# A change to a kernel

A Trainium2 kernel in Tile for eight cores. Each change is traced through the code before it is run; then its result is given, and at the end why.

## The inputs

From the reference program:

~~~python
kernel_name = 'mk_sandwich_d1_jaxref_r8_7ac624'
~~~

The reference program's inputs, by name, type and shape, before any split over the cores:

~~~text
L0_attn_hidden_states: bfloat16 [4, 256, 512]
L0_attn_Wq: bfloat16 [4096, 512]
L0_attn_Wk_down: bfloat16 [256, 512]
L0_attn_Wv_down: bfloat16 [256, 512]
L0_attn_Wk_up: bfloat16 [1024, 256]
L0_attn_Wv_up: bfloat16 [1024, 256]
L0_attn_Wo: bfloat16 [512, 4096]
L0_ffn_gate_w: bfloat16 [16, 512]
L0_ffn_w_gate_up: bfloat16 [16, 256, 512]
L0_ffn_w_down: bfloat16 [16, 512, 128]
L0_ffn_shared_w_gate_up: bfloat16 [1024, 512]
L0_ffn_shared_w_down: bfloat16 [512, 512]
~~~

## The kernel

This version passes the check below.

~~~python
from contextlib import ExitStack
from concourse import mybir
import concourse.bass as bass
from concourse.masks import make_identity
from concourse.libnrt import PhysicalAddress, get_dma_mask_from_physical, logical_to_physical_core_id
BF = mybir.dt.bfloat16
F32 = mybir.dt.float32
ALU = mybir.AluOpType
ACTF = mybir.ActivationFunctionType
AX = mybir.AxisListType
EPS = 1e-5
SCALE = 1.0 / (128.0 ** 0.5)
ALL8 = [list(range(8))]
def input_shard_spec():
    return {
        "L0_attn_hidden_states": (("core_a", "core_b"), None, None),
        "L0_attn_Wq": ("hbm", None),
        "L0_attn_Wk_up": ("hbm", None),
        "L0_attn_Wv_up": ("hbm", None),
        "L0_attn_Wo": (None, "hbm"),
    }
def phys_of(arm, rank):
    return logical_to_physical_core_id(arm.logical - arm.logical % 8 + rank, arm.node_id_4)
def n_engines(arm, src, dst):
    return bin(get_dma_mask_from_physical(phys_of(arm, src) % 128, phys_of(arm, dst))).count("1")
def route(arm, dst_rank):
    phys = phys_of(arm, dst_rank)
    pa = PhysicalAddress.from_phys(phys, node_id=arm.node_id_4)
    return dict(pid=pa.pnc, routing_id=pa.rid, dma_engine_mask=get_dma_mask_from_physical(int(arm) % 128, phys))
def kernel(tc, ins, outs):
    nc = tc.nc
    x = ins["L0_attn_hidden_states"]
    wq, wkd, wvd = ins["L0_attn_Wq"], ins["L0_attn_Wk_down"], ins["L0_attn_Wv_down"]
    wku, wvu, wo = ins["L0_attn_Wk_up"], ins["L0_attn_Wv_up"], ins["L0_attn_Wo"]
    gw, wgu, wdn = ins["L0_ffn_gate_w"], ins["L0_ffn_w_gate_up"], ins["L0_ffn_w_down"]
    sgu, sdn = ins["L0_ffn_shared_w_gate_up"], ins["L0_ffn_shared_w_down"]
    out = outs[0]
    with tc.sbuf_pool(name="const", bufs=1) as cp, tc.sbuf_pool(name="wts", bufs=1) as wp, \
            tc.sbuf_pool(name="act", bufs=1) as ap, tc.sbuf_pool(name="work", bufs=3) as kp, ExitStack() as stack:
        x_sb = [ap.tile([128, 512], BF, name=f"x_sb{c}") for c in range(2)]
        nc.sync.dma_start(out=x_sb[0][:], in_=x[0, 0:128, :])
        nc.sync.dma_start(out=x_sb[1][:], in_=x[0, 128:256, :])
        wkdT = wp.tile([128, 4, 256], BF, name="wkdT")
        wvdT = wp.tile([128, 4, 256], BF, name="wvdT")
        nc.sync.dma_start_transpose(out=wkdT[:], in_=wkd[:, :])
        nc.sync.dma_start_transpose(out=wvdT[:], in_=wvd[:, :])
        wkuT = wp.tile([128, 2, 512], BF, name="wkuT")
        wvuT = wp.tile([128, 2, 512], BF, name="wvuT")
        wqT = [wp.tile([128, 4, 512], BF, name=f"wqT{g}") for g in range(4)]
        woT = [wp.tile([128, 4, 512], BF, name=f"woT{g}") for g in range(4)]
        nc.sync.dma_start_transpose(out=wqT[0][:], in_=wq[0:512, :])
        nc.sync.dma_start_transpose(out=wkuT[:], in_=wku[:, :])
        nc.sync.dma_start_transpose(out=wvuT[:], in_=wvu[:, :])
        for g in range(1, 4):
            nc.sync.dma_start_transpose(out=wqT[g][:], in_=wq[g * 512:(g + 1) * 512, :])
            nc.sync.dma_start_transpose(out=woT[g - 1][:], in_=wo[:, (g - 1) * 512:g * 512])
        nc.sync.dma_start_transpose(out=woT[3][:], in_=wo[:, 1536:2048])
        gwT = wp.tile([128, 4, 16], BF, name="gwT")
        nc.sync.dma_start_transpose(out=gwT[:], in_=gw[:, :])
        sguT = wp.tile([128, 4, 1024], BF, name="sguT")
        nc.sync.dma_start_transpose(out=sguT[:], in_=sgu[:, :])
        sdnT = wp.tile([128, 4, 512], BF, name="sdnT")
        nc.sync.dma_start_transpose(out=sdnT[:], in_=sdn[:, :])
        wguT, wdnT = [], []
        wgu_f = wgu.rearrange("e i h -> (e i) h")
        wdn_f = wdn.rearrange("e h i -> (e h) i")
        LATE = 4
        NWARM = 20
        def load_ffn(n):
            t = wp.tile([128, 4, 512], BF, name=f"wguT{n}")
            nc.sync.dma_start_transpose(out=t[:], in_=wgu_f[n * 512:(n + 1) * 512, :])
            wguT.append(t)
            t = wp.tile([128, 1, 1024], BF, name=f"wdnT{n}")
            nc.sync.dma_start_transpose(out=t[:], in_=wdn_f[n * 1024:(n + 1) * 1024, :])
            wdnT.append(t)
        for n in range(LATE):
            load_ffn(n)
        x_own = ap.tile([128, 512], BF, name="x_own")
        ident = cp.tile([128, 128], BF, name="ident")
        make_identity(nc, ident[:])
        mask = cp.tile([128, 256], F32, name="mask")
        nc.gpsimd.memset(mask[:], 0.0)
        nc.gpsimd.affine_select(out=mask[:, 128:256], in_=mask[:, 128:256], compare_op=ALU.is_ge, fill=-1e9,
                                base=0, pattern=[[-1, 128]], channel_multiplier=1)
        iota16 = cp.tile([128, 16], F32, name="iota16")
        nc.gpsimd.iota(out=iota16[:], pattern=[[1, 16]], base=0, channel_multiplier=0,
                       allow_small_or_imprecise_dtypes=True)
        gath = [ap.tile([128, 8, 256], BF, name=f"gath{c}") for c in range(2)]
        for c in range(2):
            nc.gpsimd.memset(gath[c][:], 0.0)
        epsb = cp.tile([128, 1], F32, name="epsb")
        nc.vector.memset(epsb[:], EPS)
        zeros = cp.tile([128, 512], BF, name="zeros")
        nc.vector.memset(zeros[:], 0.0)
        scr = cp.tile([128, 3], F32, name="scr")
        nc.scalar.activation(out=scr[:, 2:3], in_=epsb[:], func=ACTF.Sqrt)
        own = nc.partition_id() % 2
        nc.scalar.dma_start(out=x_own[:], in_=x[0, bass.ds(own * 128, 128), :])
        def rstd_of(mv, n, tag):
            sd = kp.tile([128, n], F32, name="sd", tag="sd" + tag)
            rs = kp.tile([128, n], F32, name="rs", tag="rs" + tag)
            nc.scalar.activation(out=sd[:], in_=mv, func=ACTF.Sqrt, bias=epsb[:])
            nc.vector.reciprocal(out=rs[:], in_=sd[:])
            return rs
        ET = mybir.EngineType
        yp = stack.enter_context(tc.psum_pool(name="ys", bufs=1))
        with tc.psum_pool(name="ps", bufs=1) as pp, \
                tc.manual_schedule(engines={ET.PE, ET.DVE, ET.Activation, ET.Pool}):
            y_oth = yp.tile([128, 512], F32, name="y_oth", tag="y_oth")
            y_own = yp.tile([128, 512], F32, name="y_own", tag="y_own")
            side = {0: (1 - own, y_oth), 1: (own, y_own)}
            def warm(n):
                wps = pp.tile([128, 512], F32, name="wps", tag="mm", bufs=4)
                for _ in range(n):
                    nc.tensor.matmul(wps[:], lhsT=zeros[:, 0:128], rhs=zeros[:], start=True, stop=True)
            warm(7)
            st = kp.tile([128, 2, 6], F32, name="x_st")
            mv = kp.tile([128, 2, 2], F32, name="x_mv")
            sd = [kp.tile([128, 1], F32, name="x_sd", bufs=2) for c in range(2)]
            rs = [kp.tile([128, 1], F32, name="x_rs", bufs=2) for c in range(2)]
            xn = [kp.tile([128, 512], BF, name="xn", bufs=2) for c in range(2)]
            xT = ap.tile([128, 4, 256], BF, name="xT")
            def x_stats(c):
                nc.vector.bn_stats(out=st[:, c, :], in_=x_sb[c][:])
                nc.vector.bn_aggr(out=mv[:, c, :], in_=st[:, c, :])
                nc.scalar.activation(out=sd[c][:], in_=mv[:, c, 1:2], func=ACTF.Sqrt, bias=epsb[:])
            def x_norm(c):
                nc.vector.reciprocal(out=rs[c][:], in_=sd[c][:])
                nc.vector.tensor_scalar(out=xn[c][:], in0=x_sb[c][:], scalar1=mv[:, c, 0:1], scalar2=rs[c][:],
                                        op0=ALU.subtract, op1=ALU.mult)
                tp = pp.tile([128, 4, 128], BF, name="tp", tag="mm", bufs=4)
                for k in range(4):
                    nc.tensor.transpose(tp[:, k, :], xn[c][:, k * 128:(k + 1) * 128], ident[:])
                eng = nc.vector.tensor_copy if c else nc.scalar.copy
                eng(out=xT[:, :, c * 128:(c + 1) * 128], in_=tp[:])
            x_stats(0)
            x_stats(1)
            x_norm(0)
            x_norm(1)
            nc.scalar.activation(out=scr[:, 0:1], in_=epsb[:], func=ACTF.Exp)
            xc = ap.tile([128, 512], F32, name="xc")
            mx = mv[:, bass.ds(own, 1), 0:1].rearrange("p a b -> p (a b)")
            vx = mv[:, bass.ds(own, 1), 1:2].rearrange("p a b -> p (a b)")
            mxs = ap.tile([128, 1], F32, name="mxs")
            vxs = ap.tile([128, 1], F32, name="vxs")
            nc.gpsimd.tensor_copy(out=mxs[:], in_=mx)
            nc.gpsimd.tensor_copy(out=vxs[:], in_=vx)
            nc.gpsimd.tensor_scalar(out=xc[:], in0=x_own[:], scalar1=mxs[:], scalar2=None, op0=ALU.subtract)
            cmpT = ap.tile([128, 4, 8, 32], BF, name="cmpT")
            xTv = xT[:].rearrange("p k (m jh jp) -> p k jp jh m", jh=4, jp=2)
            for half in range(2):
                lat = pp.tile([128, 4, 4, 32], F32, name="lat", tag="mm", bufs=4)
                for hq in range(4):
                    hk = half * 4 + hq
                    for k in range(4):
                        for q in range(4):
                            jp, w = q // 2, q % 2
                            wd = wvdT if w else wkdT
                            nc.tensor.matmul(lat[q * 32:(q + 1) * 32, :, hq, :],
                                             lhsT=wd[:, k, hk * 32:(hk + 1) * 32],
                                             rhs=xTv[:, k, jp], start=(k == 0), stop=(k == 3),
                                             tile_position=(0, q * 32))
                eng = nc.scalar.copy if half else nc.vector.tensor_copy
                eng(out=cmpT[:, :, half * 4:half * 4 + 4, :], in_=lat[:])
            kT = ap.tile([128, 4, 256], BF, name="kT")
            v_sb = ap.tile([128, 2, 512], BF, name="v_sb")
            def k_up(hp):
                kps = pp.tile([128, 2, 256], F32, name="kps", tag="mm", bufs=4)
                for i in range(2):
                    h = hp * 2 + i
                    for c in range(2):
                        nc.tensor.matmul(kps[:, i, :], lhsT=wkuT[:, c, h * 128:(h + 1) * 128],
                                         rhs=cmpT[:, c].rearrange("p a b -> p (a b)"), start=(c == 0), stop=(c == 1))
                nc.vector.tensor_copy(out=kT[:, hp * 2:hp * 2 + 2, :], in_=kps[:])
            def v_up(s):
                vps = pp.tile([128, 512], F32, name="vps", tag="mm", bufs=4)
                for c in range(2):
                    nc.tensor.matmul(vps[:], lhsT=cmpT[:, 2 + c, s * 4:s * 4 + 4, :].rearrange("p a b -> p (a b)"),
                                     rhs=wvuT[:, c, :], start=(c == 0), stop=(c == 1))
                nc.scalar.copy(out=v_sb[:, s, :], in_=vps[:])
            qT, P, PT, oT, sums, nmax, sm = {}, {}, {}, {}, {}, {}, {}
            def Q(g, hp):
                if hp == 0:
                    qT[g] = kp.tile([128, 2, 4, 128], BF, name="qT", bufs=3)
                qps = pp.tile([128, 2, 256], F32, name="qps", tag="mm", bufs=4)
                for i in range(2):
                    h = hp * 2 + i
                    for k in range(4):
                        nc.tensor.matmul(qps[:, i, :], lhsT=wqT[g][:, k, h * 128:(h + 1) * 128], rhs=xT[:, k, :],
                                         start=(k == 0), stop=(k == 3))
                eng = nc.vector.tensor_copy if hp and g else nc.scalar.copy
                eng(out=qT[g][:, :, hp * 2:hp * 2 + 2, :].rearrange("p c i t -> p i c t"),
                    in_=qps[:].rearrange("p i (c t) -> p i c t", c=2))
            def S(g, c, b):
                n = 128 * (c + 1)
                per = 4 // (c + 1)
                if b == 0:
                    P[g, c] = kp.tile([128, 4, n], BF, name="P", tag=f"P{c}", bufs=2)
                    sums[g, c] = kp.tile([128, 4], F32, name="sums", tag="sums", bufs=4)
                    nmax[g, c] = kp.tile([128, 4], F32, name="nmax", tag="nmax", bufs=4)
                sps = pp.tile([128, per, n], F32, name="sps", tag="s", bufs=2)
                for i in range(per):
                    nc.tensor.matmul(sps[:, i, :], lhsT=qT[g][:, c, b * per + i, :], rhs=kT[:, g, 0:n],
                                     start=True, stop=True)
                sm[g, c, b] = kp.tile([128, per, n], F32, name="sm", tag="sm", bufs=4)
                for i in range(per):
                    h = b * per + i
                    nc.vector.tensor_tensor_reduce(out=sm[g, c, b][:, i, :], in0=sps[:, i, :], in1=mask[:, 256 - n:256],
                                                   scale=-SCALE, scalar=3.0e38, op0=ALU.add, op1=ALU.min,
                                                   accum_out=nmax[g, c][:, h:h + 1])
            def E(g, c, b):
                per = 4 // (c + 1)
                for i in range(per):
                    h = b * per + i
                    nc.scalar.activation(out=P[g, c][:, h, :], in_=sm[g, c, b][:, i, :], func=ACTF.Exp, scale=-1.0,
                                         bias=nmax[g, c][:, h:h + 1], accum_out=sums[g, c][:, h:h + 1])
            def N(g, c):
                rec = kp.tile([128, 4], F32, name="rec", tag="rec", bufs=4)
                nc.vector.reciprocal(out=rec[:], in_=sums[g, c][:])
                for h in range(4):
                    nc.vector.tensor_scalar(out=P[g, c][:, h, :], in0=P[g, c][:, h, :], scalar1=rec[:, h:h + 1],
                                      scalar2=None, op0=ALU.mult)
            def T(g, c, s):
                if s == 0:
                    PT[g, c] = kp.tile([128, c + 1, 512], BF, name="PT", tag=f"PT{c}", bufs=2)
                pt = pp.tile([128, 4, 128], BF, name="pt", tag="mm", bufs=4)
                for h in range(4):
                    nc.tensor.transpose(pt[:, h, :], P[g, c][:, h, s * 128:(s + 1) * 128], ident[:])
                eng = nc.scalar.copy if s == 1 else nc.vector.tensor_copy
                eng(out=PT[g, c][:, s, :], in_=pt[:].rearrange("p h t -> p (h t)"))
            def PV(g, c):
                ops = pp.tile([128, 512], F32, name="ops", tag="mm", bufs=4)
                for s in range(c + 1):
                    nc.tensor.matmul(ops[:], lhsT=v_sb[:, s, g * 128:(g + 1) * 128], rhs=PT[g, c][:, s, :],
                                     start=(s == 0), stop=(s == c))
                if c == 0:
                    oT[g] = kp.tile([128, 2, 512], BF, name="oT", tag="oT", bufs=2)
                eng = nc.vector.tensor_copy if c else nc.scalar.copy
                eng(out=oT[g][:, c, :], in_=ops[:])
            def W(g, o):
                c, acc = side[o]
                for h in range(4):
                    nc.tensor.matmul(acc[:], lhsT=oT[g][:, bass.ds(c, 1), h * 128:(h + 1) * 128].rearrange("p o t -> p (o t)"),
                                     rhs=woT[g][:, h, :], start=(g == 0 and h == 0), stop=(o == 0 and g == 3 and h == 3))
            Q(0, 0)
            k_up(0)
            Q(0, 1)
            v_up(0)
            S(0, 0, 0)
            S(0, 1, 0)
            E(0, 0, 0)
            E(0, 1, 0)
            Q(1, 0)
            S(0, 1, 1)
            E(0, 1, 1)
            k_up(1)
            N(0, 0)
            v_up(1)
            Q(1, 1)
            N(0, 1)
            S(1, 0, 0)
            S(1, 1, 0)
            E(1, 0, 0)
            Q(2, 0)
            S(1, 1, 1)
            E(1, 1, 0)
            N(1, 0)
            T(0, 0, 0)
            T(0, 1, 0)
            E(1, 1, 1)
            T(0, 1, 1)
            Q(2, 1)
            PV(0, 0)
            PV(0, 1)
            N(1, 1)
            for g in (1, 2):
                S(g + 1, 0, 0)
                S(g + 1, 1, 0)
                E(g + 1, 0, 0)
                E(g + 1, 1, 0)
                if g == 1:
                    Q(3, 0)
                S(g + 1, 1, 1)
                W(g - 1, 0)
                N(g + 1, 0)
                T(g, 0, 0)
                T(g, 1, 0)
                E(g + 1, 1, 1)
                T(g, 1, 1)
                N(g + 1, 1)
                if g == 1:
                    Q(3, 1)
                else:
                    W(1, 1)
                PV(g, 0)
                PV(g, 1)
                if g == 1:
                    W(0, 1)
            W(2, 0)
            T(3, 0, 0)
            T(3, 1, 0)
            T(3, 1, 1)
            PV(3, 0)
            PV(3, 1)
            W(2, 1)
            W(3, 0)
            got = ap.tile([128, 512], BF, name="got")
            nc.vector.memset(got[:, 0:2], 0.0)
            y_sb = ap.tile([128, 512], BF, name="y_sb")
            nc.scalar.copy(out=y_sb[:], in_=y_oth[:])
            W(3, 1)
            warm(NWARM)
        with tc.collective(replica_groups=ALL8, shared_outs=[got[:]], sems=1, alternate_barrier_sems=True) as cc:
            (recv,) = cc.sems
            for arm in tc.SwitchCoreId([mybir.EngineType.Pool], n=256):
                r = arm.logical % 8
                kw = route(arm, r ^ 1)
                assert bin(kw["dma_engine_mask"]).count("1") == 16
                cc.remote_dma(got[:], y_sb[:], remote_sem=recv, **kw)
            cc.wait_inc(recv, 16, acquire=[got[:]])
        for n in range(LATE, 8):
            load_ffn(n)
        with tc.psum_pool(name="ps2", bufs=1) as pp:
            nc.tensor.matmul(y_own[:], lhsT=ident[:], rhs=got[:], start=False, stop=True)
            z = y_own
            stz = kp.tile([128, 6], F32, name="stz", tag="st1")
            mvz = kp.tile([128, 2], F32, name="mvz")
            cov = kp.tile([128, 1], F32, name="cov")
            zx = ap.tile([128, 512], F32, name="zx")
            nc.vector.bn_stats(out=stz[:], in_=z[:])
            nc.vector.bn_aggr(out=mvz[:], in_=stz[:])
            sdz = kp.tile([128, 1], F32, name="sdz")
            rsz = kp.tile([128, 1], F32, name="rsz")
            nc.scalar.activation(out=sdz[:], in_=mvz[:, 1:2], func=ACTF.Sqrt, bias=epsb[:])
            nc.vector.tensor_tensor_reduce(out=zx[:], in0=z[:], in1=xc[:], scale=2.0 / 512, scalar=0.0, op0=ALU.mult,
                                           op1=ALU.add, accum_out=cov[:])
            nc.vector.reciprocal(out=rsz[:], in_=sdz[:])
            u = kp.tile([128, 1], F32, name="u")
            v1 = kp.tile([128, 1], F32, name="v1")
            nc.vector.scalar_tensor_tensor(out=u[:], in0=mvz[:, 1:2], scalar=rsz[:], in1=cov[:], op0=ALU.mult, op1=ALU.add)
            nc.vector.scalar_tensor_tensor(out=v1[:], in0=u[:], scalar=rsz[:], in1=vxs[:], op0=ALU.mult, op1=ALU.add)
            sd1 = kp.tile([128, 1], F32, name="sd1")
            rs1 = kp.tile([128, 1], F32, name="rs1")
            nc.scalar.activation(out=sd1[:], in_=v1[:], func=ACTF.Sqrt, bias=epsb[:])
            x1 = ap.tile([128, 512], F32, name="x1")
            nc.vector.scalar_tensor_tensor(out=x1[:], in0=z[:], scalar=rsz[:], in1=xc[:], op0=ALU.mult, op1=ALU.add)
            m1 = kp.tile([128, 1], F32, name="m1")
            nc.gpsimd.tensor_mul(out=m1[:], in0=mvz[:, 0:1], in1=rsz[:])
            nc.vector.reciprocal(out=rs1[:], in_=sd1[:])
            hn = [ap.tile([128, 256], BF, name=f"hn{c}") for c in range(2)]
            for c in range(2):
                nc.vector.tensor_scalar(out=hn[c][:], in0=x1[:, c * 256:(c + 1) * 256], scalar1=m1[:],
                                        scalar2=rs1[:], op0=ALU.subtract, op1=ALU.mult)
            nc.scalar.activation(out=scr[:, 1:2], in_=rs1[:], func=ACTF.Silu)
            shz = ap.tile([128, 1], F32, name="shz")
            nc.gpsimd.tensor_sub(out=shz[:], in0=m1[:], in1=mxs[:])
            nc.gpsimd.tensor_scalar(out=x1[:], in0=x1[:], scalar1=shz[:], scalar2=None, op0=ALU.subtract)
            hT = [ap.tile([128, 2, 128], BF, name=f"hT{c}") for c in range(2)]
            for c in range(2):
                tp = pp.tile([128, 2, 128], BF, name="tp2", tag="tp", bufs=2)
                for k in range(2):
                    nc.tensor.transpose(tp[:, k, :], hn[c][:, k * 128:(k + 1) * 128], ident[:])
                (nc.vector.tensor_copy if c else nc.scalar.copy)(out=hT[c][:], in_=tp[:])
            lg = pp.tile([128, 16], F32, name="lg", tag="lg")
            for k in range(4):
                nc.tensor.matmul(lg[:], lhsT=hT[k // 2][:, k % 2, :], rhs=gwT[:, k, :], start=(k == 0), stop=(k == 3))
            lgs = ap.tile([128, 16], F32, name="lgs")
            nc.vector.tensor_copy(out=lgs[:], in_=lg[:])
            m8 = ap.tile([128, 8], F32, name="m8")
            i8 = ap.tile([128, 8], mybir.dt.uint32, name="i8")
            nc.vector.max(out=m8[:], in_=lgs[:])
            nc.vector.max_index(out=i8[:], in_max=m8[:], in_values=lgs[:])
            i8f = ap.tile([128, 2], F32, name="i8f")
            nc.vector.tensor_copy(out=i8f[:], in_=i8[:, 0:2])
            dlt = ap.tile([128, 1], F32, name="dlt")
            nc.vector.tensor_sub(out=dlt[:], in0=m8[:, 0:1], in1=m8[:, 1:2])
            th = ap.tile([128, 1], F32, name="th")
            nc.scalar.activation(out=th[:], in_=dlt[:], func=ACTF.Tanh, scale=0.5)
            c12 = ap.tile([128, 2], F32, name="c12")
            nc.vector.tensor_scalar(out=c12[:, 0:1], in0=th[:], scalar1=0.5, scalar2=0.5, op0=ALU.mult, op1=ALU.add)
            nc.vector.tensor_scalar(out=c12[:, 1:2], in0=th[:], scalar1=-0.5, scalar2=0.5, op0=ALU.mult, op1=ALU.add)
            cmb = ap.tile([128, 16], F32, name="cmb")
            cm2 = ap.tile([128, 16], F32, name="cm2")
            nc.vector.tensor_scalar(out=cmb[:], in0=iota16[:], scalar1=i8f[:, 0:1], scalar2=c12[:, 0:1],
                                    op0=ALU.is_equal, op1=ALU.mult)
            nc.vector.tensor_scalar(out=cm2[:], in0=iota16[:], scalar1=i8f[:, 1:2], scalar2=c12[:, 1:2],
                                    op0=ALU.is_equal, op1=ALU.mult)
            nc.vector.tensor_add(out=cmb[:], in0=cmb[:], in1=cm2[:])
            y2 = yp.tile([128, 512], F32, name="y2", tag="y_oth")
            n_dn = [0]
            def down(act, w_list):
                nb = len(w_list)
                tpa = pp.tile([128, nb, 128], BF, name="tpa", tag="tp", bufs=2)
                for b in range(nb):
                    nc.tensor.transpose(tpa[:, b, :], act[:, b * 128:(b + 1) * 128], ident[:])
                aT = kp.tile([128, nb, 128], BF, name="aT", tag="aT")
                nc.vector.tensor_copy(out=aT[:], in_=tpa[:])
                for b in range(nb):
                    nc.tensor.matmul(y2[:], lhsT=aT[:, b, :], rhs=w_list[b], start=(n_dn[0] == 0), stop=(n_dn[0] == 19))
                    n_dn[0] += 1
            gps = pp.tile([128, 512], F32, name="gps", tag="gu", bufs=3)
            ups = pp.tile([128, 512], F32, name="ups", tag="gu", bufs=3)
            for k in range(4):
                nc.tensor.matmul(gps[:], lhsT=hT[k // 2][:, k % 2, :], rhs=sguT[:, k, 0:512], start=(k == 0), stop=(k == 3))
            for k in range(4):
                nc.tensor.matmul(ups[:], lhsT=hT[k // 2][:, k % 2, :], rhs=sguT[:, k, 512:1024], start=(k == 0), stop=(k == 3))
            ssl = kp.tile([128, 512], BF, name="ssl")
            nc.scalar.activation(out=ssl[:], in_=gps[:], func=ACTF.Silu)
            sact = kp.tile([128, 512], BF, name="sact")
            nc.vector.tensor_tensor(out=sact[:], in0=ups[:], in1=ssl[:], op=ALU.mult)
            down(sact, [sdnT[:, b, :] for b in range(4)])
            for n in range(8):
                gu = pp.tile([128, 2, 2, 128], F32, name="gu", tag="gu", bufs=3)
                for k in range(4):
                    nc.tensor.matmul(gu[:].rearrange("p a b c -> p (a b c)"), lhsT=hT[k // 2][:, k % 2, :], rhs=wguT[n][:, k, :],
                                     start=(k == 0), stop=(k == 3))
                sl = kp.tile([128, 2, 128], BF, name="sl")
                nc.scalar.activation(out=sl[:], in_=gu[:, :, 0, :], func=ACTF.Silu)
                act = kp.tile([128, 256], BF, name="act")
                for i in range(2):
                    e = 2 * n + i
                    nc.vector.scalar_tensor_tensor(out=act[:, i * 128:(i + 1) * 128], in0=gu[:, i, 1, :],
                                                   scalar=cmb[:, e:e + 1], in1=sl[:, i, :], op0=ALU.mult, op1=ALU.mult)
                down(act, [wdnT[n][:, 0, i * 512:(i + 1) * 512] for i in range(2)])
            stf = kp.tile([128, 6], F32, name="stf", tag="st1")
            mvf = kp.tile([128, 2], F32, name="mvf")
            nc.vector.bn_stats(out=stf[:], in_=y2[:])
            nc.vector.bn_aggr(out=mvf[:], in_=stf[:])
            nmf = kp.tile([128, 1], F32, name="nmf")
            nc.vector.tensor_scalar(out=nmf[:], in0=mvf[:, 0:1], scalar1=-1.0, scalar2=None, op0=ALU.mult)
            rsf = rstd_of(mvf[:, 1:2], 1, "f")
            cen = [ap.tile([128, 256], F32, name=f"cen{c}") for c in range(2)]
            res = [ap.tile([128, 256], BF, name=f"res{c}") for c in range(2)]
            nc.vector.tensor_scalar(out=cen[0][:], in0=y2[:, 0:256], scalar1=nmf[:], scalar2=None, op0=ALU.add)
            nc.scalar.activation(out=cen[1][:], in_=y2[:, 256:512], func=ACTF.Identity, bias=nmf[:])
            for c in range(2):
                nc.vector.scalar_tensor_tensor(out=res[c][:], in0=cen[c][:], scalar=rsf[:],
                                               in1=x1[:, c * 256:(c + 1) * 256], op0=ALU.mult, op1=ALU.add)
        outv = out.rearrange("b (j p) d -> p (b j) d", p=128)
        with tc.collective(replica_groups=ALL8, shared_outs=[g_[:] for g_ in gath], sems=2, alternate_barrier_sems=True) as cc:
            for arm in tc.SwitchCoreId([mybir.EngineType.Pool], n=256):
                r = arm.logical % 8
                if r:
                    for c in range(2):
                        cc.remote_dma(gath[c][:, r, :], res[c][:], remote_sem=cc.sems[c], **route(arm, 0))
                else:
                    cc.wait_entry_barrier(synchronizes=[g_[:] for g_ in gath])
                    for c in range(2):
                        cc.wait_inc(cc.sems[c], sum(n_engines(arm, s, 0) for s in range(1, 8)), acquire=[gath[c][:]])
        for c in range(2):
            cs = slice(c * 256, (c + 1) * 256)
            nc.scalar.dma_start(out=outv[:, 0, cs], in_=res[c][:])
            nc.sync.dma_start(out=outv[:, 1:8, cs], in_=gath[c][:, 1:8, :])
~~~

## The check

Each version is built for the chip and then run in the instruction-level simulator with its race detector on. The run must end, and the outputs must be finite and agree with the reference within bounds. A version can fail by a data race, a semaphore race, a deadlock, NaN or inf, wrong values, a read of memory that it has not written, or a refusal by the build. The simulator fills memory that was never written with NaN and refuses most reads of bytes that still belong to an earlier tile. Tile gives a tile its slot at its first write; tiles of one tag take their slots in the order in which the code first writes them, while other ready work may be reordered; a deadlock over slots is found when the kernel is built. The race detector takes semaphore waits and drains, with what follows from them, as order. Queue order serves between TensorE's matmuls and transposes, except in the row-tile case below; on another engine it does not order a compute instruction's write after an earlier compute instruction's read, whatever the distance. It also counts as data races, when nothing orders them, two engines on one PSUM bank and 32-partition quadrant, reads included; two matmuls from different row tiles of one tiling mode into one bank and quadrant; and two Pool instructions in which different Q7 cores both read or both write the same 16 partitions, the cores being counted from each operand's start partition. A wait on an engine's compute instruction covers its earlier compute instructions. Most reads of SBUF or PSUM bytes last written under another tensor's name are refused, padding included.

## Change 1, to the kernel above

~~~diff
--- before.py
+++ after.py
@@ -40,6 +40,8 @@
         x_sb = [ap.tile([128, 512], BF, name=f"x_sb{c}") for c in range(2)]
         nc.sync.dma_start(out=x_sb[0][:], in_=x[0, 0:128, :])
         nc.sync.dma_start(out=x_sb[1][:], in_=x[0, 128:256, :])
+        x_own = ap.tile([128, 512], BF, name="x_own")
+        nc.scalar.dma_start(out=x_own[:], in_=x[0, bass.ds((nc.scalar.partition_id() % 2) * 128, 128), :])
         wkdT = wp.tile([128, 4, 256], BF, name="wkdT")
         wvdT = wp.tile([128, 4, 256], BF, name="wvdT")
         nc.sync.dma_start_transpose(out=wkdT[:], in_=wkd[:, :])
@@ -65,7 +67,7 @@
         wgu_f = wgu.rearrange("e i h -> (e i) h")
         wdn_f = wdn.rearrange("e h i -> (e h) i")
         LATE = 4
-        NWARM = 20
+        NWARM = 15
         def load_ffn(n):
             t = wp.tile([128, 4, 512], BF, name=f"wguT{n}")
             nc.sync.dma_start_transpose(out=t[:], in_=wgu_f[n * 512:(n + 1) * 512, :])
@@ -75,7 +77,6 @@
             wdnT.append(t)
         for n in range(LATE):
             load_ffn(n)
-        x_own = ap.tile([128, 512], BF, name="x_own")
         ident = cp.tile([128, 128], BF, name="ident")
         make_identity(nc, ident[:])
         mask = cp.tile([128, 256], F32, name="mask")
@@ -95,7 +96,6 @@
         scr = cp.tile([128, 3], F32, name="scr")
         nc.scalar.activation(out=scr[:, 2:3], in_=epsb[:], func=ACTF.Sqrt)
         own = nc.partition_id() % 2
-        nc.scalar.dma_start(out=x_own[:], in_=x[0, bass.ds(own * 128, 128), :])
         def rstd_of(mv, n, tag):
             sd = kp.tile([128, n], F32, name="sd", tag="sd" + tag)
             rs = kp.tile([128, n], F32, name="rs", tag="rs" + tag)
@@ -215,11 +215,12 @@
                     nc.scalar.activation(out=P[g, c][:, h, :], in_=sm[g, c, b][:, i, :], func=ACTF.Exp, scale=-1.0,
                                          bias=nmax[g, c][:, h:h + 1], accum_out=sums[g, c][:, h:h + 1])
             def N(g, c):
-                rec = kp.tile([128, 4], F32, name="rec", tag="rec", bufs=4)
-                nc.vector.reciprocal(out=rec[:], in_=sums[g, c][:])
-                for h in range(4):
-                    nc.vector.tensor_scalar(out=P[g, c][:, h, :], in0=P[g, c][:, h, :], scalar1=rec[:, h:h + 1],
-                                      scalar2=None, op0=ALU.mult)
+                n = 128 * (c + 1)
+                per = 4 // (c + 1)
+                for b in range(c + 1):
+                    hs = slice(b * per, (b + 1) * per)
+                    den = sums[g, c][:, hs].rearrange("p (h o) -> p h o", o=1).broadcast_to([128, per, n])
+                    nc.gpsimd.tensor_tensor(out=P[g, c][:, hs, :], in0=P[g, c][:, hs, :], in1=den, op=ALU.divide)
             def T(g, c, s):
                 if s == 0:
                     PT[g, c] = kp.tile([128, c + 1, 512], BF, name="PT", tag=f"PT{c}", bufs=2)
@@ -309,7 +310,7 @@
             y_sb = ap.tile([128, 512], BF, name="y_sb")
             nc.scalar.copy(out=y_sb[:], in_=y_oth[:])
             W(3, 1)
-            warm(NWARM)
+            warm(3)
         with tc.collective(replica_groups=ALL8, shared_outs=[got[:]], sems=1, alternate_barrier_sems=True) as cc:
             (recv,) = cc.sems
             for arm in tc.SwitchCoreId([mybir.EngineType.Pool], n=256):
@@ -322,6 +323,9 @@
             load_ffn(n)
         with tc.psum_pool(name="ps2", bufs=1) as pp:
             nc.tensor.matmul(y_own[:], lhsT=ident[:], rhs=got[:], start=False, stop=True)
+            wps = pp.tile([128, 512], F32, name="wps2", tag="gu", bufs=3)
+            for _ in range(NWARM):
+                nc.tensor.matmul(wps[:], lhsT=zeros[:, 0:128], rhs=zeros[:], start=True, stop=True)
             z = y_own
             stz = kp.tile([128, 6], F32, name="stz", tag="st1")
             mvz = kp.tile([128, 2], F32, name="mvz")
~~~

### Trace

1. The diff, hunk by hunk.
 (a) `x_own` is allocated after the two `x_sb` loads, and its DMA is issued there on the ACT queue with `(nc.scalar.partition_id() % 2) * 128`.
 (b) `NWARM` goes from 20 to 15.
 (c), (d) The old `x_own` tile line and old DMA go; `own = nc.partition_id() % 2` stays.
 (e) `N(g, c)` loses `rec` (tag "rec", 4 bufs), a DVE reciprocal and four DVE multiplies. It gains c+1 Pool `tensor_tensor` divides on `P[g, c]` with a broadcast of `sums[g, c]`.
 (f) `warm(NWARM)` before the exchange becomes `warm(3)`, tag "mm".
 (g) A new tile `wps2`, tag "gu", bufs 3, takes 15 matmuls after the `y_own` matmul.

2. `x_own`. Who writes it before the first read? The only reader is Pool's `tensor_scalar(out=xc[:], in0=x_own[:], ...)`, traced after the DMA, so a RAW edge and a completion wait are generated. The offset is 0 for even cores and 128 for odd ones; rows 0..127 or 128..255 lie inside x's 256. The issuing engine is ACT and the value comes from an ACT register, so no register crosses engines. `own` is still defined before `side`, `mx` and `vx` use it, and both expressions give the same parity. Transposes from SP are in flight beside this load, but the Trainium skill's page on DMA bandwidth and descriptors says a transpose next to ordinary DMAs needs nothing. Only one transposing stream exists, SP.

3. Shapes in `N`.
 c=0: n=128, per=4, b=0, hs=0:4. `den` goes [128,4] to [128,4,1] to [128,4,128]. `P[g,0]` is [128,4,128], so the sides match.
 c=1: n=256, per=2. b=0 takes heads 0:2 and b=1 heads 2:4, `den` [128,2,256], and `P[g,1][:, hs, :]` is [128,2,256]. All four heads are divided exactly once.

4. Are the operands legal for Pool? `P` is BF in SBUF (pool `kp`) and `sums` is F32 in SBUF, so nothing touches PSUM. The access has three dims with an innermost step of 0 on a source, which is a repeat on a read and not a write. Tensor sources of 2 and 4 bytes are aligned. Whether Pool has `ALU.divide` in `tensor_tensor`, and with mixed dtypes, the Trainium skill does not say; it remains a small build risk.

5. Values. Before: P × (1/sum), rounded to bf16. After: P / sum, rounded to bf16. `sums` holds the accumulation of exponentials over a row; with the diagonal always unmasked and the row's extremum subtracted, each sum is at least near 1, so no zero divisor. Does every head column exist when the divide runs? E writes column `h:h + 1` for h = b*per+i. N(0,0) follows E(0,0,0), which writes 0..3. N(0,1) follows E(0,1,0) and E(0,1,1). N(1,0) follows E(1,0,0), and N(1,1) follows E(1,1,1). In the loop, N(2,1) and N(3,1) follow E(g+1,1,1). No column is NaN.

6. Pool-to-Pool hazards. Could two Q7 cores meet on the same 16 partitions? Every operand starts at partition 0 and spans 128, so core k handles partitions 16k..16k+15 for in0, in1 and out alike. The two c=1 divides touch disjoint heads. In-place reading and writing use the same elements in the same order. The preceding Pool work in this block (`mxs`, `vxs`, `xc`) touches other tiles.

7. Cross-engine waits in `N`. The waits removed were DVE on ACT (sums, P) and PE on DVE (transposes of P). The new instruction gets ACT to Pool edges and Pool to PE edges from the same tile histories. `T(0,0,0)` reads `P[0,0]` after N(0,0); `T(3,...)` after N(3,*). P and `sums` are plain pool tiles, not raw memory, so these edges exist.

8. Slots and queue order, since the block is manually scheduled. Tag `P0`, bufs 2: E(0), E(1), then E(2,0,0) needs P[0,0] released by T(0,0,0), which is traced earlier and waits on Pool's N(0,0), which waits on E(0,0,0). E(3,0,0) needs T(1,0,0) from iteration g=1, also earlier. Tag "sums", bufs 4: (0,0),(0,1),(1,0),(1,1), then (2,0) waits for N(0,0), and (3,1) waits for N(1,1), traced before the loop. Pool's queue is setup, `mxs`, `vxs`, `xc`, then N in order; `xc` waits only for the DMA issued at the start. No edge points to a later instruction, so no cycle closes.

9. Does slower Pool work leave something unfinished at the exchange? The last is N(3,1), needed by T(3,1,*), PV(3,1), W(3,0) and then `y_sb`. The remote DMA from Pool reads `y_sb` behind all of that.

10. PSUM banks. First phase: `y_oth` and `y_own` 2, "mm" 4, "s" 2, total 8. `warm(3)` takes one "mm" slot as before. Second phase: `yp` 2, "tp" 2, "lg" 1, "gu" 3, total 8. `wps2` is 512 fp32 = 2048 bytes, one bank, and does not enlarge the tag.

11. Rotation of "gu": wps2, gps, ups, then gu of n=0 takes the bank of wps2. Its release depends only on the 15 matmuls. gu n=1 waits for `gps` to be read by Silu, and n=2 for the `sact` read of `ups`. All readers are earlier in the code. No deadlock.

12. Does a `start=True` in `wps2` disturb the open group in `y_own`? The Trainium skill's PSUM page says `first_mm` clears bits only in its own 2 KiB bank. `wps2` and `y_own` are live together and hold different banks, so the `start=False` add of `got` still accumulates on W's sum. `zeros` was memset on DVE and lives in `cp` throughout. Nobody reads `wps2`, so no stale read.

13. Bank reuse between pools: if the slot of `wps2` was an "mm" or "s" bank, its last ACT or DVE reader is tied by the release. DVE's `bn_stats` of `y_own` may run while PE writes `wps2`: different banks, no collision. Its wait is on the `y_own` matmul.

14. Weighing. No ordering, slot or value fault was found. The riskiest access is the in-place Pool divide of `P`; it is closed by the tile edges from E's writes and to T's transposes. What remains is whether the builder accepts a Pool divide with a broadcast F32 operand. The forecast is that the version passes.

Verdict before the run: it passes the check (chance of passing: 84 in 100).

### Result

The version was refused by the build.

~~~text
AssertionError: tensor_tensor on nc.gpsimd: divide with in0 dt.bfloat16, in1 dt.float32 and out dt.bfloat16 has no Pool-engine datapath: with a floating-point out the Pool engine runs only pow, or add, subtract and mult on floating-point inputs (neuron-cc: NCC_IBIR766 "the Pool engine only supports pow/add/subtract/mult for float TensorTensor", or NCC_IXCG966 / NCC_IXCG083 when in0 is a 32- or 64-bit integer); use nc.vector.tensor_tensor
~~~

## Trying a fix

The build refuses `nc.gpsimd.tensor_tensor` with `op=ALU.divide`: in0 is the bfloat16 `P[g, c][:, hs, :]`, in1 the float32 `den`, a broadcast view of `sums`, and out the bfloat16 `P` again. With a floating-point out, Pool runs only pow, or add, subtract and mult on floating-point inputs. The change set this off by replacing the DVE reciprocal and multiplies in `N` with that divide; step 4 left the question open. A repair can supply 1/sum from another engine and leave Pool a multiply. The old DVE reciprocal of the four sums into `rec` does so, and the large elementwise work stays on Pool. Moving the divide to `nc.vector`, as the message suggests, would undo that move. `N` is the only printed place with a divide.

~~~diff
--- before.py
+++ after.py
@@ -218,8 +218,10 @@
                 n = 128 * (c + 1)
                 per = 4 // (c + 1)
+                rec = kp.tile([128, 4], F32, name="rec", tag="rec", bufs=4)
+                nc.vector.reciprocal(out=rec[:], in_=sums[g, c][:])
                 for b in range(c + 1):
                     hs = slice(b * per, (b + 1) * per)
-                    den = sums[g, c][:, hs].rearrange("p (h o) -> p h o", o=1).broadcast_to([128, per, n])
-                    nc.gpsimd.tensor_tensor(out=P[g, c][:, hs, :], in0=P[g, c][:, hs, :], in1=den, op=ALU.divide)
+                    inv = rec[:, hs].rearrange("p (h o) -> p h o", o=1).broadcast_to([128, per, n])
+                    nc.gpsimd.tensor_tensor(out=P[g, c][:, hs, :], in0=P[g, c][:, hs, :], in1=inv, op=ALU.mult)
             def T(g, c, s):
                 if s == 0:
~~~

Pool now runs only a floating-point mult, which the message allows, on the values that the passing version multiplied. The tile edges order `rec` from DVE to Pool. With four `rec` slots, the fifth reciprocal waits for the multiply of N(0, 0), which is earlier in every queue, so no cycle closes. The remaining risks are the broadcast operand and a fault in another hunk that the build had not reached; both look small. Chance of passing: 88 in 100.

The patched version passed the check.

The run confirms that the build accepts the Pool multiply with the broadcast float32 operand, and that the patched version passes the whole check, though it was not run on a chip. The patch cures the fault. A repair did not have to take this form: the old DVE reciprocal and multiplies of `N` would also avoid the refusal, but give up the move to Pool. It gives up one part of the change: the four reciprocals per partition return to DVE, so Pool's multiply waits for them. The other hunks passed together with it; no run tested one alone.

## Why change 1 failed

The rule comes from the message: Pool's `tensor_tensor` with a floating-point output runs only pow, or add, subtract and mult on floating-point inputs. The fault is the operation, not the shape, the broadcast or the mix of dtypes, for the patched version keeps all three and passes. Before the change these lines were protected because both the reciprocal and the `tensor_scalar` multiplies ran on DVE.

On a chip. The build refuses this version, so no program exists and nothing reaches a chip.

The trace in hindsight. Step 4 went wrong. It asked "Are the operands legal for Pool?", settled memory, alignment and the step of 0, and then left `ALU.divide` as "a small build risk". The right instruction was picked out, but its acceptance was assumed and it became a small discount in step 14.

The printed code gave a warning. Its tensor divisions use `nc.vector.reciprocal`, while its Pool arithmetic is multiply and subtract (`nc.gpsimd.tensor_mul`, `nc.gpsimd.tensor_sub`, and `tensor_scalar` with `ALU.subtract`). No floating-point divide on Pool had a precedent. That alone does not prove the refusal; the engine's operation list, known from the message, does.

Step 8 says that "`xc` waits only for the DMA issued at the start". That is too narrow: `xc` also takes `scalar1=mxs[:]`, and `mxs` is copied on Pool from `mv`, which DVE's `bn_aggr` writes. These are all earlier in the code, so the conclusion that no cycle closes is unaffected. The shapes in step 3, the slot rotation in step 8 and the bank counts in step 10 recount correctly.

To carry over. When a floating-point elementwise operation moves from VectorE to Pool as a `tensor_tensor`, check the ALU operation itself against what Pool's `tensor_tensor` accepts (pow, or add, subtract and mult on floating-point inputs), besides memory and shape. A divide can, as in the patch, become a reciprocal on VectorE and a multiply on Pool.
